# A change to a kernel

A Trainium2 kernel in raw Bass. Each change is traced through the code before it is run; then its result is given, and at the end why.

## The inputs

From the reference program:

~~~python
kernel_name = 'mk_xattn_ffn_d1_seqx_r8_c1ec95'
~~~

The reference program's inputs, by name, type and shape:

~~~text
x: float32 [32, 64, 256]
ctx_1024: float32 [32, 64, 128]
fside_BxSx2_0: float32 [32, 64, 2]
L0_xattn_Wq: float32 [256, 256]
L0_xattn_Wkv: float32 [128, 512]
L0_xattn_Wout: float32 [256, 256]
L0_xattn_bout: float32 [256]
L0_ffn_gate_weight: float32 [64, 256]
L0_ffn_gate_up_proj: float32 [64, 192, 256]
L0_ffn_down_proj: float32 [64, 256, 96]
~~~

## The kernel

This version passes the check below. Parts that the changes do not touch are left out, as marked.

~~~python
import math
import numpy as np
import concourse.bass as bass
from concourse import mybir
from contextlib import ExitStack
F32 = mybir.dt.float32
BF16 = mybir.dt.bfloat16
I32 = mybir.dt.int32
U32 = mybir.dt.uint32
ALU = mybir.AluOpType
ACT = mybir.ActivationFunctionType
AX = mybir.AxisListType
P = 128
BATCH, SEQ, DIM, CTX = 32, 64, 256, 128
HEADS, HD = 32, 8
EXPERTS, INNER, TOPK = 64, 96, 4
TOKENS = BATCH * SEQ
# ... lines 18 to 23 stand in the diff
SCALE = 1.0 / math.sqrt(HD)
TWO_PI = 2.0 * math.pi
ROW = DIM + 4
COL_DEST, COL_W, COL_EXP = DIM, DIM + 1, DIM + 2
HALF = P // 2
# ... lines 29 to 34 left out
C_ID, C_HM, C_IOTA, C_DEST, C_TRI, C_END = 0, 128, 136, 200, 204, 332
class Chain:
    def __init__(self, eng, sem, base=0):
        self.eng, self.sem, self.base, self.n = eng, sem, base, 0
    def after(self, instruction):
        self.n += 1
        instruction.then_inc(self.sem, 1)
    def sync(self):
        self.eng.wait_ge(self.sem, self.base + self.n)
def reached(eng, sem, value):
    if not isinstance(value, int) or value > 0:
        eng.wait_ge(sem, value)
def build(nc, x_d, ctxT_d, pos_d, wq_d, wk_d, wv_d, wo_d, bout_d, gate_d, gu_d, w2_d, const_d, blank_d, out_d):
# ... lines 48 to 51 left out
    with ctx:
        def sb(name, shape, dt=F32):
            return ctx.enter_context(nc.sbuf_tensor(name, shape, dt))
        def sem(name):
            return ctx.enter_context(nc.semaphore(name))
# ... lines 57 to 60 left out
        wo_sb = sb("wo_sb", [P, 2, DIM])
        gate_sb = sb("gate_sb", [P, 2, EXPERTS])
        bout_sb = sb("bout_sb", [P, DIM])
# ... lines 64 to 75 stand in the diff
        trig = sb("trig", [P, 2, TILES, 4])
        nsin = sb("nsin", [P, TILES, 4])
        x_all = sb("x_all", [P, TILES, DIM])
        shared = sb("shared", [P, 14400])
        used = [0, 0]
        def part(phase, *dims):
            n = int(np.prod(dims))
            view = shared[:, used[phase - 1]:used[phase - 1] + n]
            used[phase - 1] += n
# ... lines 85 to 95 stand in the diff
        k_cos = part(1, DIM)
        k_sin = part(1, DIM)
        k_rot = part(1, DIM)
        q_sb = part(1, DIM)
# ... lines 100 to 107 stand in the diff
        probT = part(1, 2, PPG, P)
# ... lines 109 to 154 stand in the diff
        gu_now = part(2, NW, 2, 4 * INNER)
        ids = sb("ids", [1, SUBS], I32)
        xbT = part(2, NW, 2, P)
# ... lines 158 to 165 left out
        bank = [ctx.enter_context(nc.psum_tensor(f"bank{i}", [P, 512], F32)) for i in range(8)]
        ps_q, ps_kv, ps_o, ps_c = bank[0], bank[1], bank[6], bank[7]
        ps_s, ps_t = bank[2:4], bank[4:6]
        o_view = ps_o[:, 0:PAIRS * 2 * (HD + 1)].rearrange("p (h d) -> p h d", d=HD + 1)
        RANK = 256 + EXPERTS
        pp_xT, pp_gu, pp_hT, pp_y = bank[0:2], bank[2:4], bank[4:6], bank[6:8]
        const_in = sem("const_in"); weights_in = sem("weights_in"); later_in = sem("later_in"); pos_in = sem("pos_in")
        first_in = sem("first_in"); second_in = sem("second_in"); rest_in = sem("rest_in")
        ctx_in = [sem(f"ctx_in{p}") for p in range(2)]
        consts_ready = sem("consts_ready"); dve_const = sem("dve_const")
# ... lines 176 to 199 stand in the diff
        passed = sem("passed")
        ids_in = sem("ids_in")
# ... lines 202 to 216 left out
        def alone(eng):
            eng.sem_inc(passed, 1)
# ... lines 219 to 225 left out
        def pipeline(eng, step, total=None, full=0):
# ... lines 227 to 234 left out
            for i in range(5):
                n = run(i, i % 2, i // 2, stages(i), total)
                total = total + n if total is not None else None
            start = total
            with eng.Fori(2, TILES // 2 - 1) as twos:
                base = None if start is None else twos * (2 * full) + (start - 4 * full)
# ... lines 241 to 243 left out
            total = None if start is None else start + full * (TILES - 6)
            for i in range(TILES - 1, TILES + 5):
                n = run(i, i % 2, i // 2, stages(i), total)
                total = total + n if total is not None else None
        block = ctx.enter_context(nc.Block())
        @block.sync
        def _(sp):
            tiles = x_d.rearrange("(t p) d -> p t d", p=P)
            sp.dma_start(x_all[:, 0:1], tiles[:, 0:1]).then_inc(first_in, 16)
# ... lines 253 to 262 left out
            sp.dma_start(blank[:], blank_d).then_inc(later_in, 16)
            sp.dma_start(x_all[:, 2:TILES], tiles[:, 2:TILES]).then_inc(rest_in, 16)
            sp.wait_ge(later_in, 16 * 4)
            view = rows_d.rearrange("(b p) c -> p b c", p=P)
            for k in range(8):
                reached(sp, kv_done, k // 2 + 1)
                sp.dma_start(view[:, k * INIT:(k + 1) * INIT, :],
                             blank[:].unsqueeze(1).to_broadcast([P, INIT, ROW])).then_inc(blank_rows, 16)
# ... lines 271 to 274 left out
            for p in range(2):
                sp.wait_ge(scattered[p], 16 * TOPK * TILES // 2)
            with nc.allow_non_contiguous_dma(reason="one column's number of each half block"):
                sp.dma_start(ids[:], rows_d.rearrange("(n r) c -> r n c", r=HALF)[0:1, :, COL_EXP].bitcast(I32)).then_inc(ids_in, 16)
            loads = rows_d.rearrange("(g j p) c -> g p j c", p=P, j=2)
            def load_rows(rnd, u):
# ... lines 281 to 284 left out
                sp.dma_start(xb[:, u], loads[bass.ds(rnd * NG + u, 1)].rearrange("g p j c -> (g p) j c")).then_inc(xb_in[u], 16)
            def load_down(rnd, u):
                duo = rnd * NG + u
                experts = duo_experts(mybir.EngineType.SP, duo)
                for j in range(2):
                    n, b = (2 * u + j) % NB, duo * 2 + j
                    reached(sp, y_done, (b - NB + 1) * 2)
                    for h in range(2):
                        sp.dma_start(w2_sb[:, n, h, :],
                                     w2_d[bass.ds(experts[2 * j + h], 1)].rearrange("e i d -> (e i) d")).then_inc(w2_in[n], 16)
# ... lines 295 to 312 left out
            for j in range(0, TILES, 2):
                sp.dma_start(res[:, j], res_tok[j * P:(j + 1) * P]).then_inc(res_in[j], 16)
        @block.gpsimd
        def _(pool):
            g = nc.gpsimd
# ... lines 318 to 332 stand in the diff
                s, c, o = (x[:].rearrange("p (h c two) -> p h c two", c=4, two=2) for x in (src, cos_part, sin_part))
                g.tensor_tensor(c, s, cos, ALU.mult)
                g.tensor_tensor(o[:, :, :, 0], s[:, :, :, 1], sin_e, ALU.mult)
                g.tensor_tensor(o[:, :, :, 1], s[:, :, :, 0], sin_o, ALU.mult).then_inc(parts_ready, 1)
                pool.wait_ge(parts_ready, i + 1)
                g.tensor_tensor(out[:], cos_part[:], sin_part[:], ALU.add).then_inc(ready, 1)
            def dispatch(q, ks):
                for k in ks:
                    g.indirect_dma_start(rows_d, bass.IndirectOffsetOnAxis(ap=slot_i[:, q, k:k + 1], axis=0),
                                         rows[:, q, k, :], None).then_inc(scattered[q], 16)
            def step(i, p, half, on):
                if "E" in on:
                    pool.wait_ge(rowvals_ready, i - 4)
                    alone(pool)
                    pool.wait_ge(slot_ready, i - 4)
                    alone(pool)
                    if "B" in on:
# ... lines 350 to 359 stand in the diff
                    rotate(i, k_sb, k_cos, k_sin, k_rot, kparts_ready, k_ready)
                    pool.wait_ge(q_in, i + 1)
                    reached(pool, qT_done, i)
# ... lines 363 to 389 stand in the diff
                    pool.wait_ge(yb_ready, rnd * (2 * NG) + (u + 1))
                    alone(pool)
                    g.indirect_dma_start(
                        res_d, bass.IndirectOffsetOnAxis(ap=xb[:, u // 2, u % 2, COL_DEST:COL_DEST + 1].bitcast(I32), axis=0),
                        yb[:, u % NB, :], None, bounds_check=TOKENS * TOPK - 1, oob_is_err=False).then_inc(y_scattered[u % NB], 16)
        @block.scalar
        def _(act):
# ... lines 397 to 417 stand in the diff
                q = 1 - p
                if "L" in on:
                    reached(act, kv_done, i)
                    act.dma_start(ctxT[:, q, :], ctxT_d[:, bass.ds((i + 1) * P, P)]).then_inc(ctx_in[q], 16)
                if "V" in on:
                    exp_group(i - 2, 3)
                if "R" in on:
                    if not isinstance(i, int) or i >= 6:
                        act.wait_ge(scattered[p], 16 * TOPK * (half + -2))
                    act.wait_ge(xh2_ready, i - 3)
                    for k in range(2):
                        a.copy(rows[:, p, k, 0:DIM], xh2[:, p, :])
                if "A" in on:
                    act.wait_ge(kv_done, i + 1)
                    reached(act, kparts_ready, i)
                    a.copy(k_sb[:], ps_kv[:, 0:256]).then_inc(k_in, 1)
                if "R" in on:
                    for k in range(2, TOPK):
# ... lines 436 to 453 stand in the diff
                    act.wait_ge(x2T_done, i - 2)
                    reached(act, router_done, i - 3)
# ... lines 456 to 462 stand in the diff
                                   ps_kv[r, 256:512].rearrange("p (b n d) -> p b n d", b=2, d=HD))
                    m.then_inc(v_ready, 1)
                if "B" in on:
                    exp_group(i - 1, 1)
# ... lines 467 to 505 stand in the diff
                b = duo * 2 + j
                act.wait_ge(hT_done, b + 1)
                reached(act, y_done, (b - 1) * 2)
                a.copy(hidT[:, j, :], pp_hT[j][0:INNER, 0:P]).then_inc(hidT_ready, 1)
            def fetch_weights(duo, u, j, experts):
                b = duo * 2 + j
                reached(act, gu_done, (b - NW + 1) * 2)
                a.copy(gu_now[:, (2 * u + j) % NW, 1, :],
                       gu_sb[:, bass.ds(experts[2 * j + 1], 1)].rearrange("p e c n -> p (e c n)")).then_inc(gu1_ready, 1)
# ... lines 515 to 519 left out
            def result(duo, u, rnd, j):
# ... lines 521 to 523 left out
                a.copy(yb[:, n, :], pp_y[j][:, 0:DIM]).then_inc(yb_ready, 1)
# ... lines 525 to 551 left out
        def _(dve):
# ... lines 553 to 563 stand in the diff
                prep.sync()
            dve.wait_ge(pos_in, 16)
            for axis in range(2):
# ... lines 567 to 574 stand in the diff
            link(v.tensor_scalar(turns[:], ang[:], 1.0 / TWO_PI, NEAREST, ALU.mult, ALU.add))
            link(v.tensor_scalar(turns[:], turns[:], NEAREST, None, ALU.subtract))
            link(v.scalar_tensor_tensor(ang[:], turns[:], -HI, ang[:], ALU.mult, ALU.add))
# ... lines 578 to 598 stand in the diff
                dve.wait_ge(max_ready, n + 1)
                reached(dve, t_done, n - 1)
                v.tensor_tensor(shifted[:, g % 2, :].rearrange("p (h k) -> p h k", h=HG), scores_of(g),
                                mx[:, g % 2, :].unsqueeze(2).to_broadcast([P, HG, SEQ]),
                                ALU.subtract).then_inc(shifted_ready, 1)
            def x_tile(i):
                return x_all[:, bass.ds(i, 1), :].rearrange("p o d -> p (o d)")
            def step(i, p, half, on, base_n):
                ch = Chain(dve, dve_step, base_n)
                def link(x):
                    ch.after(x)
                    ch.sync()
                B, V, M, R, L = (x in on for x in "BVMRL")
# ... lines 612 to 735 stand in the diff
                    v.tensor_copy(slot_i[:, p, :], slot_k[:]).then_inc(slot_ready, 1)
                return ch.n
# ... lines 738 to 743 left out
            def fetch_weights(duo, u, j, experts):
                b = duo * 2 + j
                reached(dve, gu_done, (b - NW + 1) * 2)
                v.tensor_copy(gu_now[:, (2 * u + j) % NW, 0, :],
                              gu_sb[:, bass.ds(experts[2 * j], 1)].rearrange("p e c n -> p (e c n)")).then_inc(gu0_ready, 1)
            def hidden(duo, u, j):
# ... lines 750 to 752 left out
                v.scalar_tensor_tensor(hid[:, j, :], pp_gu[j][:, INNER:2 * INNER], xb[:, u, j, COL_W:COL_W + 1],
                                       silu[:, j, :], ALU.mult, ALU.mult).then_inc(hid_ready, 1)
# ... lines 755 to 768 left out
            def halves(i):
                dve.wait_ge(res_in[i], 16)
                v.tensor_tensor(res[:, i, 0:2, :], res[:, i, 0:2, :], res[:, i, 2:4, :], ALU.add).then_inc(half_sum, 1)
            def whole(i):
                dve.wait_ge(half_sum, i + 1)
                v.tensor_tensor(res[:, i, 0, :], res[:, i, 0, :], res[:, i, 1, :], ALU.add).then_inc(sum_ready, 1)
            def finish(i):
                dve.wait_ge(sum_ready, i + 1)
                v.tensor_tensor(fin[:, i, :], res[:, i, 0, :], x_all[:, i, :], ALU.add).then_inc(fin_ready, 1)
# ... lines 778 to 785 left out
        def _(pe):
            t = nc.tensor
            def mm(out, lhsT, rhs, start=True, stop=True):
                return t.matmul(out, lhsT, rhs, start=start, stop=stop)
# ... lines 790 to 793 left out
            def project(ps, lhsT, w):
                for c in range(2):
                    m = mm(ps, lhsT[:, c, :], w[:, c, :], start=c == 0, stop=c == 1)
                return m
# ... lines 798 to 807 stand in the diff
                reached(pe, prob_ready, n - 1)
                for j in range(PPG):
                    m = t.transpose(ps_t[g % 2][:, j * P:(j + 1) * P], shifted[:, g % 2, j * P:(j + 1) * P], ident)
                m.then_inc(t_done, 1)
            def values(i, p, g):
                n = i * GROUPS + g
                pe.wait_ge(prob_ready, n + 1)
# ... lines 815 to 831 stand in the diff
                if "V" in on:
# ... lines 833 to 838 stand in the diff
                    mm(ps_kv[:, 0:256], ctxT[:, p, :], wk_sb[:])
                    for h in range(2):
                        for b in range(2):
                            m = mm(ps_kv[h * SEQ:(h + 1) * SEQ, 256 + b * P:256 + (b + 1) * P],
                                   ctxT[:, p, b * SEQ:(b + 1) * SEQ], wv_sb[:, h, :])
# ... lines 844 to 871 stand in the diff
                    pe.wait_ge(k_ready, i + 1)
# ... lines 873 to 879 stand in the diff
                    reached(pe, expl_ready, i - 2)
                    two_transposes(ps_c[:, 0:256], attn).then_inc(aT_done, 1)
                if "A" in on:
                    pe.wait_ge(q_ready, i + 1)
                    alone(pe)
                    two_transposes(ps_q, q_rot).then_inc(qT_done, 1)
                if "B" in on:
# ... lines 887 to 902 stand in the diff
            pe.wait_ge(slot_ready, TILES)
# ... lines 904 to 927 left out
            def down(duo, u, rnd, j):
# ... lines 929 to 932 left out
                for h in range(2):
                    r = slice(h * HALF, (h + 1) * HALF)
                    mm(pp_y[j][r, 0:DIM], hidT[:, j, r], w2_sb[:, n, h, :]).then_inc(y_done, 1)
# ... lines 936 to 950 left out
def duos(eng, beat):
# ... lines 952 to 959 left out
    with eng.Fori(1, DUOS // NG) as rounds:
        for u in range(NG):
# ... lines 962 to 968 stand in the diff
    from concourse.bass_utils import run_bass_kernel_spmd
# ... lines 970 to 974 left out
    const = np.zeros((P, C_END), np.float32)
# ... lines 976 to 1003 left out
~~~

## The check

Each version is built for the chip and then run in the instruction-level simulator with its race detector on. The run must end, and the outputs must be finite and agree with the reference within bounds. A version can fail by a data race, a semaphore race, a deadlock, NaN or inf, wrong values, a read of memory that it has not written, or a refusal by the build. The simulator fills memory that was never written with NaN and refuses most reads of bytes that still belong to an earlier tile.

## Change 1, to the kernel above

~~~diff
--- before.py
+++ after.py
@@ -18,6 +18,8 @@
 TILES = TOKENS // P
 GROUPS = 4
 HG = HEADS // GROUPS
+RG = P // GROUPS
+HR = RG // HD
 PAIRS = HEADS // 2
 PPG = PAIRS // GROUPS
 EPS = 1e-5
@@ -64,12 +66,12 @@
         const = sb("const", [P, C_END])
         blank = sb("blank", [P, ROW])
         ident = const[:, C_ID:C_ID + P]
-        hmask = const[:, C_HM:C_HM + HG]
+        hmask = sb("hmask", [P, HR])
         iota_e = const[:, C_IOTA:C_IOTA + EXPERTS]
         tri = sb("tri", [P, P], BF16)
         ones_bf = sb("ones_bf", [P, P], BF16)
         ones_e = sb("ones_e", [P, EXPERTS])
-        neg_half = sb("neg_half", [P, 1])
+        neg_half = sb("neg_half", [P, 2])
         pos_sb = sb("pos_sb", [P, TILES, 2])
         ang = sb("ang", [P, 2, TILES, 4])
         turns = sb("turns", [P, 2, TILES, 4])
@@ -85,11 +87,11 @@
             names = "abcdef"[:len(dims)]
             return view.rearrange(f"p ({' '.join(names)}) -> p {' '.join(names)}", **dict(zip(names, dims)))
         ctxT = sb("ctxT", [P, 2, P])
-        st1 = sb("st1", [P, 6])
-        mv1 = sb("mv1", [P, 2])
-        ve1 = sb("ve1", [P, 1])
-        rstd1 = sb("rstd1", [P, 1])
-        shift1 = sb("shift1", [P, 1])
+        stats = sb("stats", [P, 2, 6])
+        mv = sb("mv", [P, 2, 2])
+        var = sb("var", [P, 2])
+        rstd = sb("rstd", [P, 2])
+        shift = sb("shift", [P, 2])
         xhat = part(1, DIM)
         xhT = part(1, 2, P)
         k_sb = part(1, DIM)
@@ -100,8 +102,8 @@
         q_cos = part(1, DIM)
         q_sin = part(1, DIM)
         q_rot = part(1, DIM)
-        q_diag = part(1, 2, GROUPS, P)
-        k_mask = part(1, 2, GROUPS, HG, SEQ)
+        qT = part(1, 2, 2, P)
+        k_mask = part(1, 2, 2, 2, HR, SEQ)
         v_pair = part(1, 2, 2, PAIRS, 2, HD + 1)
         mx = sb("mx", [P, 2, HG])
         shifted = part(1, 2, HG * SEQ)
@@ -109,46 +111,35 @@
         rsum = sb("rsum", [P, HEADS])
         attn = sb("attn", [P, DIM])
         attnT = sb("attnT", [P, 2, P])
-        st2 = sb("st2", [P, 6])
-        mv2 = sb("mv2", [P, 2])
-        ve2 = sb("ve2", [P, 1])
-        rstd2 = sb("rstd2", [P, 1])
-        shift2 = sb("shift2", [P, 1])
         xh2 = sb("xh2", [P, 2, DIM])
         xh2T = sb("xh2T", [P, 2, P])
         nmx = sb("nmx", [P, 1])
         expl = sb("expl", [P, EXPERTS])
         esum = sb("esum", [P, 1])
-        resum = sb("resum", [P, 1])
-        probs = sb("probs", [P, EXPERTS])
         top8 = sb("top8", [P, 8])
         idx8 = sb("idx8", [P, 8], U32)
         idxf = sb("idxf", [P, TOPK])
         wsum = sb("wsum", [P, 1])
         wclip = sb("wclip", [P, 1])
         rwsum = sb("rwsum", [P, 1])
-        chosen = sb("chosen", [P, TOPK, EXPERTS])
-        taken = sb("taken", [P, EXPERTS], BF16)
+        chosen = sb("chosen", [P, TOPK, EXPERTS], BF16)
         rows = sb("rows", [P, 2, TOPK, ROW])
-        count = sb("count", [P, EXPERTS])
-        room = sb("room", [P, EXPERTS])
-        base = sb("base", [P, EXPERTS])
-        base_room = sb("base_room", [P, EXPERTS])
-        rank = sb("rank", [P, EXPERTS])
+        over = sb("over", [P, EXPERTS])
+        total = sb("total", [P, EXPERTS])
+        place = sb("place", [P, EXPERTS])
         opens = sb("opens", [P, EXPERTS])
-        more = sb("more", [P, EXPERTS])
         new_n = sb("new_n", [P, EXPERTS])
         first_new = sb("first_new", [P, EXPERTS + 1])
-        step_b = sb("step_b", [P, EXPERTS])
+        block_end = sb("block_end", [P, EXPERTS])
+        jump = sb("jump", [P, EXPERTS])
         spill = sb("spill", [P, EXPERTS])
-        spill_b = sb("spill_b", [P, EXPERTS])
-        open_b = sb("open_b", [P, EXPERTS])
         slot_e = sb("slot_e", [P, EXPERTS])
         slot_r = sb("slot_r", [P, EXPERTS])
+        end_new = sb("end_new", [P, EXPERTS])
         slot_ke = sb("slot_ke", [P, TOPK, EXPERTS])
         slot_k = sb("slot_k", [P, TOPK])
         slot_i = sb("slot_i", [P, 2, TOPK], I32)
-        dest = sb("dest", [P, TOPK])
+        pick = sb("pick", [P, P])
         xb = part(2, NG, 2, ROW)
         yb = part(2, NB, DIM)
         w2_sb = part(2, NB, 2, DIM)[0:INNER]
@@ -176,24 +167,22 @@
         angles_ready = sem("angles_ready"); trig_ready = sem("trig_ready")
         blank_rows = sem("blank_rows")
         gu_in = sem("gu_in")
-        var1_ready = sem("var1_ready"); rstd1_ready = sem("rstd1_ready"); shift1_ready = sem("shift1_ready"); xhat_ready = sem("xhat_ready")
+        var_ready = sem("var_ready"); rstd_ready = sem("rstd_ready"); shift_ready = sem("shift_ready"); xhat_ready = sem("xhat_ready")
         xT_done = sem("xT_done"); xhT_ready = sem("xhT_ready")
         kv_done = sem("kv_done"); q_done = sem("q_done")
         k_in = sem("k_in"); q_in = sem("q_in"); kparts_ready = sem("kparts_ready"); qparts_ready = sem("qparts_ready")
         k_ready = sem("k_ready"); q_ready = sem("q_ready")
         kT_done = sem("kT_done"); qT_done = sem("qT_done")
-        qdiag_ready = sem("qdiag_ready"); kmask_ready = sem("kmask_ready"); v_ready = sem("v_ready")
+        qT_ready = sem("qT_ready"); kmask_ready = sem("kmask_ready"); v_ready = sem("v_ready")
         s_done = sem("s_done"); max_ready = sem("max_ready"); shifted_ready = sem("shifted_ready")
         t_done = sem("t_done"); prob_ready = sem("prob_ready"); av_done = sem("av_done")
         rsum_ready = sem("rsum_ready"); attn_ready = sem("attn_ready")
         aT_done = sem("aT_done"); attnT_ready = sem("attnT_ready"); wo_done = sem("wo_done")
-        bias_added = sem("bias_added"); x2_ready = sem("x2_ready")
-        var2_ready = sem("var2_ready"); rstd2_ready = sem("rstd2_ready"); shift2_ready = sem("shift2_ready"); xh2_ready = sem("xh2_ready")
-        slot_e_ready = sem("slot_e_ready"); step_ready = sem("step_ready"); open_ready = sem("open_ready")
-        base_moved = sem("base_moved"); base_ready = sem("base_ready")
+        x2_ready = sem("x2_ready")
+        xh2_ready = sem("xh2_ready")
         x2T_done = sem("x2T_done"); xh2T_ready = sem("xh2T_ready"); router_done = sem("router_done")
         nmx_ready = sem("nmx_ready"); expl_ready = sem("expl_ready")
-        taken_ready = sem("taken_ready"); rank_done = sem("rank_done"); rank_read = sem("rank_read"); slot_ready = sem("slot_ready")
+        chosen_ready = sem("chosen_ready"); rank_done = sem("rank_done"); rank_read = sem("rank_read"); slot_ready = sem("slot_ready")
         rowvals_ready = sem("rowvals_ready")
         scattered = [sem(f"scattered{p}") for p in range(2)]
         dve_step = sem("dve_step")
@@ -318,15 +307,14 @@
             g.memset(neg_half[:], -0.5).then_inc(consts_ready, 1)
             g.memset(ones_e[:], 1.0).then_inc(consts_ready, 1)
             g.memset(ones_bf[:], 1.0).then_inc(consts_ready, 1)
-            g.memset(q_diag[:], 0.0).then_inc(consts_ready, 1)
             g.memset(v_pair[:], 0.0).then_inc(consts_ready, 1)
-            pool.wait_ge(consts_ready, 5)
+            pool.wait_ge(consts_ready, 4)
             for h in range(2):
                 r = slice(h * SEQ, (h + 1) * SEQ)
                 g.memset(v_pair[r, :, :, :, h, HD:HD + 1].rearrange("p s b n o -> p (s b n) o"), 1.0).then_inc(consts_ready, 1)
-            def rstd(var, out, ready, n, done):
-                pool.wait_ge(ready, n)
-                g.tensor_tensor(out[:], var[:], neg_half[:], ALU.pow).then_inc(done, 1)
+            def deviations(i, both):
+                pool.wait_ge(var_ready, i + 2)
+                g.tensor_tensor(rstd[:, both], var[:, both], neg_half[:, both], ALU.pow).then_inc(rstd_ready, 1)
             def rotate(i, src, cos_part, sin_part, out, parts_ready, ready):
                 alone(pool)
                 cos, sin_e, sin_o = factors(i)
@@ -350,10 +338,10 @@
                         dispatch(1 - p, range(2))
                 if "M" in on:
                     reached(pool, xh2_ready, i - 3)
-                    rstd(ve2, rstd2, var2_ready, i - 2, rstd2_ready)
                 if "L" in on:
                     reached(pool, xhat_ready, i + 1)
-                    rstd(ve1, rstd1, var1_ready, i + 2, rstd1_ready)
+                if "L" in on or "M" in on:
+                    deviations(i, slice(0 if "L" in on else 1, 2 if "M" in on else 1))
                 if "A" in on:
                     pool.wait_ge(k_in, i + 1)
                     reached(pool, kT_done, i)
@@ -363,27 +351,11 @@
                     rotate(i, q_sb, q_cos, q_sin, q_rot, qparts_ready, q_ready)
                 if "E" in on:
                     dispatch(1 - p, range(2 if "B" in on else 0, TOPK))
-                if "A" in on:
-                    if isinstance(i, int) and i == 0:
-                        pool.wait_ge(later_in, 16 * 4)
-                    pool.wait_ge(xhat_ready, i + 1)
-                    tile = x_all[:, bass.ds(i, 1), :].rearrange("p o d -> p (o d)")
-                    g.tensor_tensor(tile, tile, bout_sb[:], ALU.add).then_inc(bias_added, 1)
-                if "R" in on:
-                    pool.wait_ge(rank_read, i - 3)
-                    g.tensor_tensor(slot_e[:], rank[:], base[:], ALU.add).then_inc(slot_e_ready, 1)
-                    pool.wait_ge(step_ready, i - 3)
-                    g.tensor_tensor(open_b[:], step_b[:], opens[:], ALU.mult).then_inc(open_ready, 1)
-                    pool.wait_ge(open_ready, i - 3)
-                    pool.wait_ge(slot_e_ready, i - 3)
-                    g.tensor_tensor(base[:], base[:], open_b[:], ALU.add).then_inc(base_moved, 1)
-                    pool.wait_ge(base_moved, i - 3)
-                    g.tensor_tensor(base_room[:], base[:], room[:], ALU.add).then_inc(base_ready, 1)
                 if isinstance(i, int) and i == 4:
                     pool.wait_ge(blank_rows, 16 * 8)
-            pool.wait_ge(consts_ready, 7)
-            rstd(ve1, rstd1, var1_ready, 1, rstd1_ready)
-            pool.wait_ge(dve_const, 7)
+            pool.wait_ge(consts_ready, 6)
+            deviations(-1, slice(0, 1))
+            pool.wait_ge(dve_const, 9)
             pipeline(pool, step)
             with pool.Fori(0, DUOS // NG) as rnd:
                 for u in range(2 * NG):
@@ -397,21 +369,21 @@
             a = nc.scalar
             def kmask_part(i, p, hs):
                 for h in hs:
-                    m = a.activation(k_mask[:, p, :, h, :], ps_kv[:, 0:256].rearrange("p (g k) -> p g k", g=GROUPS),
-                                     ACT.Copy, scale=hmask[:, h:h + 1])
+                    m = a.activation(k_mask[:, p, :, :, h, :].rearrange("p c b k -> p (c b) k"),
+                                     ps_kv[:, 0:256].rearrange("p (g k) -> p g k", g=4), ACT.Copy, scale=hmask[:, h:h + 1])
                 return m
             def exp_group(i, g):
                 n = i * GROUPS + g
                 act.wait_ge(t_done, n + 1)
-                reached(act, av_done, n - 1)
+                reached(act, av_done, 2 * (n - 1))
                 a.activation(probT[:, g % 2].rearrange("p j q -> p (j q)"), ps_t[g % 2][:], ACT.Exp,
                              scale=SCALE).then_inc(prob_ready, 1)
             def turned_x(i):
                 act.wait_ge(xT_done, i + 1)
                 reached(act, q_done, i)
                 a.copy(xhT[:].rearrange("p c t -> p (c t)"), ps_q[:, 0:256]).then_inc(xhT_ready, 1)
-            def normed(out, x, rstd_, shift_):
-                return a.activation(out, x, ACT.Identity, scale=rstd_[:, 0:1], bias=shift_[:, 0:1])
+            def normed(out, x, n):
+                return a.activation(out, x, ACT.Identity, scale=rstd[:, n:n + 1], bias=shift[:, n:n + 1])
             def x_tile(i):
                 return x_all[:, bass.ds(i, 1), :].rearrange("p o d -> p (o d)")
             def step(i, p, half, on):
@@ -436,18 +408,18 @@
                         m = a.copy(rows[:, p, k, 0:DIM], xh2[:, p, :])
                     m.then_inc(rowvals_ready, 1)
                 if "M" in on:
-                    act.wait_ge(shift2_ready, i - 2)
+                    act.wait_ge(shift_ready, i + 2)
                     reached(act, rowvals_ready, i - 4)
                     reached(act, x2T_done, i - 4)
-                    normed(xh2[:, q, :], x_tile(i + -3), rstd2, shift2).then_inc(xh2_ready, 1)
+                    normed(xh2[:, q, :], x_tile(i + -3), 1).then_inc(xh2_ready, 1)
                 if "A" in on:
                     act.wait_ge(q_done, i + 1)
                     reached(act, qparts_ready, i)
                     a.copy(q_sb[:], ps_q[:, 256:512]).then_inc(q_in, 1)
                 if "L" in on:
-                    act.wait_ge(shift1_ready, i + 2)
+                    act.wait_ge(shift_ready, i + 2)
                     reached(act, xT_done, i + 1)
-                    normed(xhat[:], x_tile(i + 1), rstd1, shift1).then_inc(xhat_ready, 1)
+                    normed(xhat[:], x_tile(i + 1), 0).then_inc(xhat_ready, 1)
                 if "B" in on:
                     exp_group(i - 1, 0)
                 if "M" in on:
@@ -456,7 +428,7 @@
                     a.copy(xh2T[:].rearrange("p c t -> p (c t)"), ps_c[:, 0:256]).then_inc(xh2T_ready, 1)
                 if "A" in on:
                     if not isinstance(i, int) or i >= 2:
-                        act.wait_ge(av_done, GROUPS * (i - 1))
+                        act.wait_ge(av_done, 2 * GROUPS * (i - 1))
                     for h in range(2):
                         r = slice(h * SEQ, (h + 1) * SEQ)
                         m = a.copy(v_pair[r, p, :, :, h, 0:HD],
@@ -467,39 +439,34 @@
                 if "A" in on:
                     act.wait_ge(kT_done, i + 1)
                     if not isinstance(i, int) or i >= 2:
-                        act.wait_ge(s_done, GROUPS * (i - 1))
-                    kmask_part(i, p, range(0, 3))
+                        act.wait_ge(s_done, 2 * GROUPS * (i - 1))
+                    kmask_part(i, p, range(0, 2))
                 if "M" in on:
-                    reached(act, taken_ready, i - 3)
+                    reached(act, chosen_ready, i - 3)
                     act.wait_ge(nmx_ready, i - 2)
                     a.activation(expl[:], ps_c[:, 256:256 + EXPERTS], ACT.Exp, bias=nmx[:, 0:1],
                                  accum_out=esum[:, 0:1]).then_inc(expl_ready, 1)
                 if "A" in on:
-                    kmask_part(i, p, range(3, 4))
+                    kmask_part(i, p, range(2, 3))
                 if "V" in on:
                     act.wait_ge(aT_done, i - 1)
                     reached(act, wo_done, i - 2)
                     a.copy(attnT[:].rearrange("p c t -> p (c t)"), ps_c[:, 0:256]).then_inc(attnT_ready, 1)
                 if "A" in on:
-                    kmask_part(i, p, range(4, 5))
+                    kmask_part(i, p, range(3, HR)).then_inc(kmask_ready, 1)
                     act.wait_ge(qT_done, i + 1)
-                    for b in range(2):
-                        r = slice(b * SEQ, (b + 1) * SEQ)
-                        m = a.copy(q_diag[r, p, :, r], ps_q[r, 0:256].rearrange("p (g q) -> p g q", g=GROUPS))
-                    m.then_inc(qdiag_ready, 1)
+                    a.copy(qT[:, p].rearrange("p c t -> p (c t)"), ps_q[:, 0:256]).then_inc(qT_ready, 1)
                 if "B" in on:
                     exp_group(i - 1, 2)
-                if "A" in on:
-                    kmask_part(i, p, range(5, HG)).then_inc(kmask_ready, 1)
                 if "L" in on:
                     turned_x(i + 1)
-            act.wait_ge(shift1_ready, 1)
-            normed(xhat[:], x_tile(0), rstd1, shift1).then_inc(xhat_ready, 1)
+            act.wait_ge(shift_ready, 1)
+            normed(xhat[:], x_tile(0), 0).then_inc(xhat_ready, 1)
             act.wait_ge(angles_ready, 1)
             a.activation(trig[:], ang[:], ACT.Sin).then_inc(trig_ready, 1)
             act.wait_ge(const_in, 16)
-            act.wait_ge(consts_ready, 7)
-            a.activation(expl[:, 0:1], neg_half[:], ACT.Exp).then_inc(passed, 1)
+            act.wait_ge(consts_ready, 6)
+            a.activation(expl[:, 0:2], neg_half[:], ACT.Exp).then_inc(passed, 1)
             turned_x(0)
             pipeline(act, step)
             def turned_hidden(duo, j):
@@ -553,11 +520,11 @@
             v = nc.vector
             first = Chain(dve, dve_step)
             dve.wait_ge(first_in, 16)
-            first.after(v.bn_stats(st1[:], x_all[:, 0, :]))
+            first.after(v.bn_stats(stats[:, 0], x_all[:, 0, :]))
             first.sync()
-            first.after(v.bn_aggr(mv1[:], st1[:]))
+            first.after(v.bn_aggr(mv[:, 0], stats[:, 0]))
             first.sync()
-            v.tensor_scalar(ve1[:], mv1[:, 1:2], EPS, None, ALU.add).then_inc(var1_ready, 1)
+            v.tensor_scalar(var[:, 0:1], mv[:, 0, 1:2], EPS, None, ALU.add).then_inc(var_ready, 1)
             prep = Chain(dve, dve_const)
             def link(instruction):
                 prep.after(instruction)
@@ -567,8 +534,8 @@
                 for f in range(2):
                     m = v.tensor_scalar(ang[:, 0, :, 2 * axis + f], pos_sb[:, :, axis], 10000.0 ** (-f / 2), None, ALU.mult)
             link(m)
-            dve.wait_ge(rstd1_ready, 1)
-            v.scalar_tensor_tensor(shift1[:], mv1[:, 0:1], -1.0, rstd1[:], ALU.mult, ALU.mult).then_inc(shift1_ready, 1)
+            dve.wait_ge(rstd_ready, 1)
+            v.scalar_tensor_tensor(shift[:, 0:1], mv[:, 0, 0:1], -1.0, rstd[:, 0:1], ALU.mult, ALU.mult).then_inc(shift_ready, 1)
             link(v.tensor_scalar(ang[:, 1], ang[:, 0], math.pi / 2, None, ALU.add))
             NEAREST = 1.5 * 2.0 ** 23
             HI = 6.28125
@@ -578,21 +545,24 @@
             link(v.scalar_tensor_tensor(ang[:], turns[:], -(TWO_PI - HI), ang[:], ALU.mult, ALU.add))
             v.tensor_scalar(ang[:], ang[:], 3.1415925, -3.1415925, ALU.min, ALU.max).then_inc(angles_ready, 1)
             dve.wait_ge(const_in, 16)
+            v.tensor_tensor(hmask[:], const[:, C_HM:C_HM + HR], const[:, C_HM + HR:C_HM + 2 * HR], ALU.add)
             v.tensor_copy(tri[:], const[:, C_TRI:C_TRI + P])
-            v.tensor_copy(dest[:], const[:, C_DEST:C_DEST + TOPK])
-            v.memset(count[:], 0.0)
-            v.memset(room[:], 0.0)
-            v.memset(base[:], 0.0)
-            v.memset(base_room[:], 0.0)
+            for p in range(2):
+                v.tensor_scalar(rows[:, p, :, COL_DEST].bitcast(I32), const[:, C_DEST:C_DEST + TOPK],
+                                float((p - 2) * P * TOPK), None, ALU.add)
+            link(v.memset(pick[:], 0.0))
+            v.memset(over[:], 0.0)
+            v.memset(block_end[:], 0.0)
             v.memset(first_new[:, 0:1], 0.0)
             v.memset(rows[:, :, :, COL_EXP + 1:ROW], 0.0)
+            link(v.memset(pick[0:1, :], 1.0))
             dve.wait_ge(trig_ready, 1)
             link(v.tensor_scalar(nsin[:], trig[:, 0], -1.0, None, ALU.mult))
-            dve.wait_ge(consts_ready, 7)
+            dve.wait_ge(consts_ready, 6)
             def scores_of(g):
                 return ps_s[g % 2][:].rearrange("p (h k) -> p h k", h=HG)
             def group_max(i, g):
-                dve.wait_ge(s_done, i * GROUPS + g + 1)
+                dve.wait_ge(s_done, 2 * (i * GROUPS + g + 1))
                 v.tensor_reduce(mx[:, g % 2, :], scores_of(g), AX.X, ALU.max).then_inc(max_ready, 1)
             def group_shift(i, g):
                 n = i * GROUPS + g
@@ -612,124 +582,112 @@
                 q = 1 - p
                 if M:
                     dve.wait_ge(wo_done, i - 2)
-                    dve.wait_ge(bias_added, i - 2)
                     v.tensor_tensor(x_tile(i + -3), ps_c[:, 256:512], x_tile(i + -3), ALU.add).then_inc(x2_ready, 1)
                 if L:
                     if isinstance(i, int) and i < 2:
                         dve.wait_ge((second_in, rest_in)[i], 16)
-                    ch.after(v.bn_stats(st1[:], x_tile(i + 1)))
+                    ch.after(v.bn_stats(stats[:, 0], x_tile(i + 1)))
                 if M:
                     dve.wait_ge(x2_ready, i - 2)
                     alone(dve)
-                    ch.after(v.bn_stats(st2[:], x_tile(i + -3)))
+                    ch.after(v.bn_stats(stats[:, 1], x_tile(i + -3)))
+                if B:
+                    group_max(i - 1, 0)
+                both = slice(0 if L else 1, 2 if M else 1)
                 if L or M:
                     ch.sync()
                     alone(dve)
                 if L:
-                    ch.after(v.bn_aggr(mv1[:], st1[:]))
+                    ch.after(v.bn_aggr(mv[:, 0], stats[:, 0]))
                 if M:
-                    ch.after(v.bn_aggr(mv2[:], st2[:]))
-                if B:
-                    group_max(i - 1, 0)
-                if M:
-                    ch.sync()
-                    v.tensor_scalar(ve2[:], mv2[:, 1:2], EPS, None, ALU.add).then_inc(var2_ready, 1)
-                if L:
-                    ch.sync()
-                    v.tensor_scalar(ve1[:], mv1[:, 1:2], EPS, None, ALU.add).then_inc(var1_ready, 1)
+                    ch.after(v.bn_aggr(mv[:, 1], stats[:, 1]))
                 if R:
                     dve.wait_ge(expl_ready, i - 3)
-                    ch.after(v.reciprocal(resum[:], esum[:]))
+                    alone(dve)
+                    ch.after(v.max(top8[:], expl[:]))
+                if L or M:
+                    ch.sync()
+                    v.tensor_scalar(var[:, both], mv[:, both, 1], EPS, None, ALU.add).then_inc(var_ready, 1)
                 if B:
                     group_shift(i - 1, 0)
+                if L or M:
+                    dve.wait_ge(rstd_ready, i + 2)
+                if L:
+                    reached(dve, xhat_ready, i + 1)
+                if M:
+                    reached(dve, xh2_ready, i - 3)
+                if L or M:
+                    v.scalar_tensor_tensor(shift[:, both], mv[:, both, 0], -1.0, rstd[:, both], ALU.mult, ALU.mult).then_inc(shift_ready, 1)
                 if R:
                     ch.sync()
-                    ch.after(v.tensor_scalar(probs[:], expl[:], resum[:, 0:1], None, ALU.mult))
-                if M:
-                    dve.wait_ge(rstd2_ready, i - 2)
-                    reached(dve, xh2_ready, i - 3)
-                    v.scalar_tensor_tensor(shift2[:], mv2[:, 0:1], -1.0, rstd2[:], ALU.mult, ALU.mult).then_inc(shift2_ready, 1)
-                if R:
-                    ch.sync()
                     alone(dve)
-                if R:
-                    ch.after(v.max(top8[:], probs[:]))
-                if R:
-                    ch.sync()
-                    alone(dve)
-                    ch.after(v.max_index(idx8[:], top8[:], probs[:]))
-                if L:
-                    dve.wait_ge(rstd1_ready, i + 2)
-                    reached(dve, xhat_ready, i + 1)
-                    v.scalar_tensor_tensor(shift1[:], mv1[:, 0:1], -1.0, rstd1[:], ALU.mult, ALU.mult).then_inc(shift1_ready, 1)
+                    ch.after(v.max_index(idx8[:], top8[:], expl[:]))
+                    ch.after(v.tensor_reduce(wsum[:], top8[:, 0:TOPK], AX.X, ALU.add))
                 if B:
                     group_max(i - 1, 1)
                 if R:
                     ch.sync()
                     ch.after(v.tensor_copy(idxf[:], idx8[:, 0:TOPK]))
-                    ch.after(v.tensor_reduce(wsum[:], top8[:, 0:TOPK], AX.X, ALU.add))
+                    ch.after(v.scalar_tensor_tensor(wclip[:], esum[:], 1e-12, wsum[:], ALU.mult, ALU.max))
                 if B:
                     group_shift(i - 1, 1)
                 if R:
                     ch.sync()
-                    ch.after(v.tensor_tensor(chosen[:], iota_e.unsqueeze(1).to_broadcast([P, TOPK, EXPERTS]),
-                                             idxf[:].unsqueeze(2).to_broadcast([P, TOPK, EXPERTS]), ALU.is_equal))
-                    ch.after(v.tensor_scalar(wclip[:], wsum[:], 1e-12, None, ALU.max))
-                if R:
-                    ch.sync()
+                    ch.after(v.reciprocal(rwsum[:], wclip[:]))
                     with nc.allow_low_precision(reason="zeros and ones"):
-                        v.tensor_reduce(taken[:], chosen[:].rearrange("p k e -> p e k"), AX.X, ALU.add).then_inc(taken_ready, 1)
-                    ch.after(v.reciprocal(rwsum[:], wclip[:]))
+                        v.tensor_tensor(chosen[:], iota_e.unsqueeze(1).to_broadcast([P, TOPK, EXPERTS]),
+                                        idxf[:].unsqueeze(2).to_broadcast([P, TOPK, EXPERTS]), ALU.is_equal).then_inc(chosen_ready, 1)
                 if V:
-                    dve.wait_ge(av_done, GROUPS * (i - 1))
+                    dve.wait_ge(av_done, 2 * GROUPS * (i - 1))
                     v.reciprocal(rsum[:], o_view[:, :, HD]).then_inc(rsum_ready, 1)
+                if B:
+                    group_max(i - 1, 2)
                 if V:
                     dve.wait_ge(rsum_ready, i - 1)
                     reached(dve, aT_done, i - 2)
                     v.tensor_tensor(attn[:].rearrange("p (h d) -> p h d", d=HD), o_view[:, :, 0:HD],
                                     rsum[:].unsqueeze(2).to_broadcast([P, HEADS, HD]), ALU.mult).then_inc(attn_ready, 1)
-                if B:
-                    group_max(i - 1, 2)
                 if R:
                     dve.wait_ge(rank_done, i - 3)
-                    v.tensor_tensor(rank[:], ps_c[:, RANK:RANK + EXPERTS], count[:], ALU.add)
-                    v.tensor_tensor(count[:], ps_c[:, RANK + EXPERTS:RANK + 2 * EXPERTS], count[:], ALU.add).then_inc(rank_read, 1)
+                    ch.after(v.tensor_tensor(total[:], ps_c[:, RANK + EXPERTS:RANK + 2 * EXPERTS], over[:], ALU.add))
+                    ch.after(v.tensor_tensor(place[:], ps_c[:, RANK:RANK + EXPERTS], over[:], ALU.add))
                 if M:
                     dve.wait_ge(router_done, i - 2)
                     v.tensor_reduce(nmx[:], ps_c[:, 256:256 + EXPERTS], AX.X, ALU.max, negate=True).then_inc(nmx_ready, 1)
                 if B:
                     group_shift(i - 1, 2)
                 if R:
-                    dve.wait_ge(rank_read, i - 3)
-                    reached(dve, base_ready, i - 4)
-                    ch.after(v.tensor_tensor(opens[:], count[:], room[:], ALU.is_gt))
-                    ch.after(v.scalar_tensor_tensor(more[:], room[:], float(HALF), count[:], ALU.add, ALU.is_lt))
-                    ch.after(v.tensor_tensor(spill[:], rank[:], room[:], ALU.is_ge))
+                    ch.sync()
+                    ch.after(v.tensor_scalar(opens[:], total[:], 0.0, None, ALU.is_gt))
                 if B:
                     group_max(i - 1, 3)
                 if R:
                     ch.sync()
-                    link(v.tensor_tensor(new_n[:], opens[:], more[:], ALU.add))
+                    link(v.scalar_tensor_tensor(new_n[:], total[:], float(HALF), opens[:], ALU.is_gt, ALU.add))
                     ch.after(v.tensor_tensor_scan(first_new[:, 1:EXPERTS + 1], ones_e[:], new_n[:], first_new[:, 0:1], ALU.mult, ALU.add))
-                    dve.wait_ge(rowvals_ready, i - 3)
-                    v.tensor_scalar(rows[:, p, :, COL_W], top8[:, 0:TOPK], rwsum[:, 0:1], None, ALU.mult)
+                    ch.after(v.scalar_tensor_tensor(over[:], new_n[:], float(-HALF), total[:], ALU.mult, ALU.add))
                 if B:
                     group_shift(i - 1, 3)
                 if R:
                     ch.sync()
-                    ch.after(v.scalar_tensor_tensor(step_b[:], first_new[:, 0:EXPERTS], float(HALF), base_room[:], ALU.mult, ALU.subtract))
-                    v.scalar_tensor_tensor(room[:], new_n[:], float(HALF), room[:], ALU.mult, ALU.add).then_inc(step_ready, 1)
-                    ch.sync()
-                    v.tensor_copy(first_new[:, 0:1], first_new[:, EXPERTS:EXPERTS + 1])
-                    ch.after(v.tensor_tensor(spill_b[:], spill[:], step_b[:], ALU.mult))
-                    ch.after(v.tensor_copy(rows[:, p, :, COL_DEST].bitcast(I32), dest[:]))
+                    ch.after(v.scalar_tensor_tensor(jump[:], first_new[:, 0:EXPERTS], float(HALF), block_end[:], ALU.mult, ALU.subtract))
+                    ch.after(v.tensor_tensor(slot_e[:], place[:], block_end[:], ALU.add))
+                    dve.wait_ge(rowvals_ready, i - 3)
+                    v.tensor_tensor(rows[:, p, :, COL_W], top8[:, 0:TOPK], rwsum[:, 0:1].to_broadcast([P, TOPK]), ALU.mult)
+                    ch.sync()
+                    ch.after(v.scalar_tensor_tensor(spill[:], place[:], 0.0, jump[:], ALU.is_ge, ALU.mult))
+                    ch.after(v.scalar_tensor_tensor(end_new[:], new_n[:], float(HALF), jump[:], ALU.mult, ALU.add))
+                    ch.after(v.tensor_copy(first_new[:, 0:1], first_new[:, EXPERTS:EXPERTS + 1]))
                     v.tensor_copy(rows[:, p, :, COL_EXP].bitcast(I32), idx8[:, 0:TOPK])
                     ch.sync()
-                    dve.wait_ge(slot_e_ready, i - 3)
-                    ch.after(v.tensor_tensor(slot_r[:], slot_e[:], spill_b[:], ALU.add))
-                    ch.after(v.tensor_scalar(dest[:], dest[:], float(P * TOPK), None, ALU.add))
-                    ch.sync()
-                    link(v.tensor_tensor(slot_ke[:], chosen[:], slot_r[:].unsqueeze(1).to_broadcast([P, TOPK, EXPERTS]), ALU.mult))
+                    ch.after(v.tensor_tensor(slot_r[:], slot_e[:], spill[:], ALU.add))
+                    ch.after(v.tensor_tensor(end_new[:], end_new[:], opens[:], ALU.mult))
+                    v.tensor_scalar(rows[:, p, :, COL_DEST].bitcast(I32), rows[:, p, :, COL_DEST].bitcast(I32),
+                                    float(2 * P * TOPK), None, ALU.add)
+                    ch.sync()
+                    ch.after(v.tensor_tensor(slot_ke[:], chosen[:], slot_r[:].unsqueeze(1).to_broadcast([P, TOPK, EXPERTS]), ALU.mult))
+                    ch.after(v.tensor_tensor(block_end[:], block_end[:], end_new[:], ALU.add))
+                    ch.sync()
                     link(v.tensor_reduce(slot_k[:], slot_ke[:], AX.X, ALU.add))
                     if not isinstance(i, int) or i >= 6:
                         dve.wait_ge(scattered[p], 16 * TOPK * (half + -2))
@@ -798,10 +756,17 @@
             def scores(i, p, g):
                 n = i * GROUPS + g
                 if g == 0:
-                    pe.wait_ge(qdiag_ready, i + 1)
+                    pe.wait_ge(qT_ready, i + 1)
                     pe.wait_ge(kmask_ready, i + 1)
                 reached(pe, shifted_ready, n - 1)
-                mm(ps_s[g % 2][:], q_diag[:, p, g, :], k_mask[:, p, g].rearrange("p h k -> p (h k)")).then_inc(s_done, 1)
+                r = slice(g * RG, (g + 1) * RG)
+                for c in range(2):
+                    for b in range(2):
+                        q = slice(b * SEQ, (b + 1) * SEQ)
+                        m = mm(ps_s[g % 2][q, c * 256:(c + 1) * 256], qT[r, p, c, q],
+                               k_mask[r, p, c, b].rearrange("p h k -> p (h k)"))
+                        if c == 1:
+                            m.then_inc(s_done, 1)
             def turn(i, g):
                 n = i * GROUPS + g
                 pe.wait_ge(shifted_ready, n + 1)
@@ -815,17 +780,17 @@
                 if g == 0:
                     pe.wait_ge(v_ready, i + 1)
                     reached(pe, attn_ready, i)
-                sixteen, b = divmod(g, 2)
                 for j in range(PPG):
-                    for row in range(2):
-                        pair = (2 * sixteen + row) * PPG + j
-                        m = mm(ps_o[b * SEQ:(b + 1) * SEQ, pair * 18:(pair + 1) * 18],
-                               probT[:, g % 2, j, row * SEQ:(row + 1) * SEQ],
+                    pair = (j // 2) * (PAIRS // 2) + g * 2 + j % 2
+                    for b in range(2):
+                        q = slice(b * SEQ, (b + 1) * SEQ)
+                        m = mm(ps_o[q, pair * 18:(pair + 1) * 18], probT[:, g % 2, j, q],
                                v_pair[:, p, b, pair].rearrange("p h d -> p (h d)"))
-                m.then_inc(av_done, 1)
+                        if j == PPG - 1:
+                            m.then_inc(av_done, 1)
             def turn_x(i):
                 pe.wait_ge(xhat_ready, i + 1)
-                reached(pe, qdiag_ready, i)
+                reached(pe, qT_ready, i)
                 two_transposes(ps_q[:, 0:256], xhat).then_inc(xT_done, 1)
             def step(i, p, half, on):
                 q = 1 - p
@@ -833,6 +798,7 @@
                     turn(i - 2, 3)
                 if "B" in on:
                     scores(i - 1, q, 0)
+                    scores(i - 1, q, 1)
                 if "A" in on:
                     reached(pe, kmask_ready, i)
                     pe.wait_ge(ctx_in[p], 16 * (half + 1))
@@ -844,28 +810,28 @@
                     m.then_inc(kv_done, 1)
                 if "V" in on:
                     values(i - 2, p, 2)
-                if "B" in on:
-                    scores(i - 1, q, 1)
+                    values(i - 2, p, 3)
                 if "A" in on:
                     pe.wait_ge(xhT_ready, i + 1)
                     project(ps_q[:, 256:512], xhT, wq_sb).then_inc(q_done, 1)
                 if "B" in on:
                     turn(i - 1, 0)
-                if "V" in on:
-                    values(i - 2, p, 3)
                 if "M" in on:
                     pe.wait_ge(xh2_ready, i - 2)
                     two_transposes(ps_c[:, 0:256], xh2[:, q]).then_inc(x2T_done, 1)
                 if "B" in on:
+                    turn(i - 1, 1)
                     scores(i - 1, q, 2)
-                    turn(i - 1, 1)
+                    scores(i - 1, q, 3)
                 if "M" in on:
                     pe.wait_ge(xh2T_ready, i - 2)
                     project(ps_c[:, 256:256 + EXPERTS], xh2T, gate_sb).then_inc(router_done, 1)
                 if "R" in on:
-                    pe.wait_ge(taken_ready, i - 3)
-                    mm(ps_c[:, RANK:RANK + EXPERTS], tri[:], taken[:])
-                    mm(ps_c[:, RANK + EXPERTS:RANK + 2 * EXPERTS], ones_bf[:], taken[:]).then_inc(rank_done, 1)
+                    pe.wait_ge(chosen_ready, i - 3)
+                    for part_of, cols in ((tri, RANK), (ones_bf, RANK + EXPERTS)):
+                        for k in range(TOPK):
+                            m = mm(ps_c[:, cols:cols + EXPERTS], part_of[:], chosen[:, k, :], start=k == 0, stop=k == TOPK - 1)
+                    m.then_inc(rank_done, 1)
                 if "A" in on:
                     pe.wait_ge(v_ready, i + 1)
                     alone(pe)
@@ -873,7 +839,6 @@
                     alone(pe)
                     two_transposes(ps_kv, k_rot).then_inc(kT_done, 1)
                 if "B" in on:
-                    scores(i - 1, q, 3)
                     values(i - 1, q, 0)
                 if "V" in on:
                     pe.wait_ge(attn_ready, i - 1)
@@ -887,16 +852,18 @@
                     turn(i - 1, 2)
                 if "V" in on:
                     pe.wait_ge(attnT_ready, i - 1)
-                    project(ps_c[:, 256:512], attnT, wo_sb).then_inc(wo_done, 1)
+                    for c in range(2):
+                        mm(ps_c[:, 256:512], attnT[:, c, :], wo_sb[:, c, :], start=c == 0, stop=False)
+                    mm(ps_c[:, 256:512], pick[:], bout_sb[:], start=False).then_inc(wo_done, 1)
                 if "B" in on:
                     values(i - 1, q, 1)
                 if "L" in on:
                     turn_x(i + 1)
                 if isinstance(i, int) and i == 1:
                     pe.wait_ge(later_in, 16 * 4)
-                    pe.wait_ge(dve_const, 7)
+                    pe.wait_ge(dve_const, 9)
             pe.wait_ge(const_in, 16)
-            pe.wait_ge(consts_ready, 7)
+            pe.wait_ge(consts_ready, 6)
             turn_x(0)
             pe.wait_ge(weights_in, 16 * 3)
             pipeline(pe, step)
@@ -962,7 +929,7 @@
             beat(at(rounds, u))
     for u in range(2):
         beat(at(DUOS // NG, u))
-CHAIN_FULL = 25
+CHAIN_FULL = 26
 def kernel(x, ctx_1024, fside_BxSx2_0, L0_xattn_Wq, L0_xattn_Wkv, L0_xattn_Wout, L0_xattn_bout,
            L0_ffn_gate_weight, L0_ffn_gate_up_proj, L0_ffn_down_proj):
     import concourse.bacc as bacc
~~~

### Trace

1. The diff, hunk by hunk.
- Constants: `RG = 32`, `HR = 4`.
- Buffers: `hmask` becomes a [P,4] tile and `neg_half` [P,2]. `stats/mv/var/rstd/shift` hold both layer norms. `qT` replaces `q_diag`, and `k_mask` is [2,2,2,4,64]. `chosen` is BF16. `over/total/place/block_end/jump/end_new` replace `count/room/base/...`, and `pick` is new.
- Semaphores: merged `var_ready/rstd_ready/shift_ready`; new `qT_ready` and `chosen_ready`; the bias, base and step ones are dropped.
- Pool: 4+2 const memsets, one `deviations`; bias add and base update removed.
- ACT: `kmask_part`, `normed`, `qT` copy, doubled `av_done` and `s_done` waits.
- DVE: prelude and `step` rewritten.
- PE: row-sliced scores, reordered values, rank accumulated over k, bias by matmul.
- `CHAIN_FULL` 25 to 26.

2. Is `hmask` right? The old use had 64 rows with 8 heads per half, and the new one has 32 rows with 4 heads. Assuming the old columns are (r%64)//8==h, as that use requires, column h plus column h+4 gives (r%32)//8==h. The write carries no increment, but a later linked DVE instruction follows it. Pool's `pool.wait_ge(dve_const, 9)` precedes `k_ready`, then `kT_done`, then the ACT read. VectorE is a strict FIFO. Closed.

3. Prelude counts. Old links: `link(m)`, `ang[:,1]`, two `turns`, two `ang`, `nsin`, which is 7. Two `pick` memsets make 9, matching every wait. The first `pick` link syncs before row 0 is set to 1. Pool memsets are `neg_half`, `ones_e`, `ones_bf`, `v_pair`, so 4, plus two column memsets makes 6. Closed.

4. Does the chain total match? A full DVE step has: two `bn_stats` (2), two `bn_aggr` (4), `max` 5, `max_index` 6, `wsum` 7, `idxf` 8, `wclip` 9, `rwsum` 10, `total` 11, `place` 12, `opens` 13, `new_n` 14, scan 15, `over` 16, `jump` 17, `slot_e` 18, `spill` 19, `end_new` 20, `first_new` 21, `slot_r` 22, `end_new` 23, `slot_ke` 24, `block_end` 25, `slot_k` 26. The constant is 26; the old list gives 25 likewise.

5. Merged norm semaphores. L runs for i=0..14 and M for 3..18, so "L or M" is unbroken over 0..18. The prelude gives 1 and step i gives i+2. `deviations(-1)` waits 1; step 0 waits 2; step 18 waits 20. Can Pool overwrite `rstd` while ACT reads it? Column 0 is preceded by `reached(pool, xhat_ready, i + 1)` and column 1 by `reached(pool, xh2_ready, i - 3)`. DVE waits the same two before `shift`. Its read of the old `rstd` precedes its next `var_ready`.

6. Scores layout. For g=3: `r`=96..127, `qT[r,p,c,q]` is [32,64], `k_mask[r,p,c,b]` is [32,256], output 64 partitions × 256 columns. The Trainium skill allows starts 0/32/64/96 for tile positions, rows by the operands and columns by the output. All four matmuls of one group share a row tile. Adjacent groups use different banks, so the different-row-tile collision does not arise between them; g and g+2 share a bank but `reached(pe, shifted_ready, n - 1)` separates them. A second start in the bank clears bits, not finished data. The two c==1 increments give 2 per group, and DVE waits `2 * (i * GROUPS + g + 1)`.

7. Head order. Group columns are (c,h,k), so transpose j holds heads c*16+g*4+2*(j%2) and the next, with c=j//2. The pair is c*8+g*2+j%2, which is `(j // 2) * (PAIRS // 2) + g * 2 + j % 2`. Output partition b*64+q is the token; `v_pair[:, p, b, pair]` carries both heads over keys. `av_done` counts 2 per group; `2 * (n - 1)` covers group n-2, the last user of `probT[g % 2]`, and `2 * GROUPS * (i - 1)` covers tile i-2.

8. WAR on `qT` and `k_mask`: at step i≥2 ACT waits `s_done` 8(i-1), all of tile i-2, before both writes. PE rewrites `ps_kv` after `kmask_ready` i, and `turn_x(i+1)` rewrites `ps_q` after `qT_ready` i+1.

9. Does the new order deadlock? Step i: scores 0 and 1 need only last step's shifts, `qT` and `k_mask`. DVE max 0, var, shift 0; Pool rstd; DVE `shift`; ACT `xh2`; PE turn 0, x2T, turn 1 (DVE shift 1 needs only scores 1 and an old turn), scores 2 and 3 (shifts 0 and 1). DVE's `group_max(i - 1, 2)` now precedes `attn`, yet PE issues scores 2 before the `attn_ready` wait. `rank_done` follows `chosen_ready`, which DVE gives earlier. ACT's `exp_group(i-1,2)` needs values 0, issued before turn 2. No cycle.

10. `rank_read` is no longer incremented. Does anyone wait on it? The Pool wait went with its block, and no printed wait remains. Then what stops `wo` overwriting columns 320..447 before `total/place` read them? DVE reads them before `nmx_ready`; ACT's `expl` follows, and PE does `reached(pe, expl_ready, i - 2)` before aT and `wo`. V ends at i=17, inside M's range, so the order holds wherever R and V meet. It also keeps the engines apart in bank `ps_c`.

11. Rank and bias groups. Rank: start at k==0, stop at k==3; the second group starts after the first has ended, so the skill's interleaved-group hazard is absent. `wo`: start at c=0, then c=1, then `pick` with start False, consecutive. `pick` with row 0 of ones yields bout row 0 for every token. PE waits `later_in` and `dve_const` 9 at the end of i=1; the first `wo` is i=2. The removed Pool add leaves `x_tile` with DVE as its writer; the ACT xhat read is ordered by `xhat_ready` waits or through `wo_done`.

12. Block arithmetic. With over=count-room and block_end=base+room: `total`>0 is the old `opens`, `total`>64 the old `more`, `place`>=0 the old `spill`. `slot_e`=place+block_end=rank+base. `end_new`=(64·new_n+jump)·opens advances block_end as base and room did. Every RAW has a `ch.sync()` between, including `opens` to `new_n`, `jump` to `spill`, and `slot_r` to `slot_ke`. `chosen` is read after the `rank_done` wait, which follows `chosen_ready`.

13. Destinations. Does the parity match? R handles tile i-4. Tile 0 is i=4, p=0: dest-1024+1024. Tile 1 is i=5, p=1: dest-512+1024=dest+512. Tile 2 adds another 1024. Correct. The in-place write follows `rowvals_ready`, before which ACT waited `scattered[p]`.

14. Router weights: top/max(esum·1e-12, wsum) equals the old normalised ratio. `expl` and `esum` are read before `chosen` on DVE, and ACT rewrites them after `chosen_ready` i-3. Prelude `expl[:, 0:2]` matches `neg_half`. DVE reads at most one PSUM tensor in each new instruction.

15. Space: phase 1 is 256+256+1024+1024+512+2048+1152+1024+1024=8320 of 14400, smaller than before. The SP loads into phase 2 follow the scatter of all tiles.

16. No fault was found. The riskiest access is PE's `wo` over the rank columns, closed by `reached(pe, expl_ready, i - 2)`. The K=32 tile at partition 96 is the remaining build risk. The forecast is a pass.

Verdict before the run: it passes the check (chance of passing: 82 in 100).

### Result

The version passed the check.

## Why change 1 passed

A near version failed with a data race:

~~~text
RaceCondition: Single-core race (core 0)
WRITE(pick) without proper synchronization with prior op WRITE(pick) which is DVE instruction #17, but this WRITE is only synchronized with DVE instructions through #11.
Prior Instruction I-2850 : DVE Memset out=[dt.float32@pick_set:[[128, 128], [1, 128]]] mode=Const constant=0 
Current Instruction I-2855 : DVE Memset out=[dt.float32@pick_set:[[128, 1], [1, 128]]] mode=Const constant=1065353216  update:S[dve_const]++1
~~~

From that version to this one (the hunks that bear on the fault; 11 others are left out):

~~~diff
--- before.py
+++ after.py
@@ -348,5 +355,6 @@
                     pool.wait_ge(blank_rows, 16 * 8)
             pool.wait_ge(consts_ready, 6)
-            pool.wait_ge(dve_const, 8)
+            deviations(-1, slice(0, 1))
+            pool.wait_ge(dve_const, 9)
             pipeline(pool, step)
             with pool.Fori(0, DUOS // NG) as rnd:
@@ -539,5 +551,5 @@
                 v.tensor_scalar(rows[:, p, :, COL_DEST].bitcast(I32), const[:, C_DEST:C_DEST + TOPK],
                                 float((p - 2) * P * TOPK), None, ALU.add)
-            v.memset(pick[:], 0.0)
+            link(v.memset(pick[:], 0.0))
             v.memset(over[:], 0.0)
             v.memset(block_end[:], 0.0)
@@ -848,5 +862,5 @@
                 if isinstance(i, int) and i == 1:
                     pe.wait_ge(later_in, 16 * 4)
-                    pe.wait_ge(dve_const, 8)
+                    pe.wait_ge(dve_const, 9)
             pe.wait_ge(const_in, 16)
             pe.wait_ge(consts_ready, 6)
~~~

The easiest place to break is the new `pick` tile, since two DVE memsets write it and the second overwrites row 0. In the near version `v.memset(pick[:], 0.0)` carried no increment, and `link(v.memset(pick[0:1, :], 1.0))` followed after four other memsets with no wait between.

The message names exactly this pair: I-2855 writes `pick` over I-2850, DVE instruction #17, while DVE was synchronized only through #11. The deciding rule is the checker's, read from the message: a DVE write that overlaps an earlier DVE write needs a wait or an explicit drain that covers the earlier one's completion. The Trainium skill says the VectorE drain does not make a same-engine read-after-write safe; for write-after-write it does not say.

Here `link(v.memset(pick[:], 0.0))` increments `dve_const`, and `prep.sync()` waits for that value before row 0 is written. The extra link turns 8 into 9, and both printed waits, on Pool and on PE, say `wait_ge(dve_const, 9)`. PE meets its wait at the end of step 1, before the first `wo` matmul reads `pick` in step 2.

The other risks close too: `CHAIN_FULL = 26` matches the `ch.after` count, and `reached(pe, expl_ready, i - 2)` guards the rank columns.

On a chip. No chip run of this version is shown, and a pass in the simulator leaves that open.

The trace in hindsight. The forecast was right. Step 3 decided it: it counted 7 old links plus two `pick` memsets to 9 and saw that the first link syncs before row 0 is set, which is the pair the near version raced on. Step 16 nonetheless ranked the `wo` write as riskiest.

Recounted: 26 chain links now and 25 before, 8320 elements in phase 1, and rank columns 320 to 447.

Step 2 assumed the left-out constant layout of `hmask`; steps 5 and 10 assumed stage ranges from left-out lines; step 15 leaned on partly left-out SP loads. The result settles these for the simulator, and settles that the build takes the 32-row operands at partition 96.

To carry over. When a change initializes a tile by filling it and then overwriting part of it on the same engine, DVE or Pool, check that the fill or a later compute instruction of that engine increments a semaphore which the second write waits on, directly or through another engine's wait and increment, or that an explicit drain stands between, and that every fixed wait value on that semaphore which has to cover the extra increment or later ones counts it.
